# A change to a kernel

A Trainium2 kernel in raw Bass. Each change is traced through the code before it is run; then its result is given, and at the end why.

## The inputs

From the reference program:

~~~python
kernel_name = 'mk_conv_preact_d4_conv_nchw128_r2_4c5b57'
~~~

The reference program's inputs, by name, type and shape:

~~~text
x: float32 [16, 64, 32, 32]
L0_conv_W_in: float32 [128, 64]
L0_conv_conv_w: float32 [64, 1, 4]
L0_conv_conv_b: float32 [64]
L0_conv_W_xproj: float32 [8, 64]
L0_conv_W_dt: float32 [64, 4]
L0_conv_b_dt: float32 [64]
L0_conv_A_log: float32 [64, 2]
L0_conv_D_param: float32 [64]
L0_conv_W_out: float32 [64, 64]
L0_conv_ln_g: float32 [64]
L0_conv_ln_b: float32 [64]
L1_conv_gamma: float32 [64]
L1_conv_beta: float32 [64]
L1_conv_w_lbp: float32 [64, 64, 3, 3]
L1_conv_w_1x1: float32 [64, 64, 1, 1]
L1_conv_b_1x1: float32 [64]
L2_conv_w1: float32 [32, 64]
L2_conv_b1: float32 [32]
L2_conv_a1: float32 []
L2_conv_w2: float32 [32, 64]
L2_conv_b2: float32 [32]
L2_conv_a2: float32 []
L2_conv_wa: float32 [64, 64]
L2_conv_ba: float32 [64]
L2_conv_aa: float32 []
L3_conv_theta_s: float32 [64, 2]
L3_conv_w_dw: float32 [64]
L3_conv_w_pw: float32 [64, 64]
~~~

## The kernel

This version passes the check below. Parts that the changes do not touch are left out, as marked.

~~~python
import numpy as np
import concourse.bass as bass
from concourse import mybir
from concourse.alu_op_type import AluOpType as ALU
from contextlib import ExitStack
F32 = mybir.dt.float32
F32R = mybir.dt.float32r
BF16 = mybir.dt.bfloat16
ACT = mybir.ActivationFunctionType
AX = mybir.AxisListType
P = 128
IMAGES, C, HH, WW = 16, 64, 32, 32
L = HH * WW
HALF = L // 2
PAIRS = IMAGES // 2
# ... lines 16 to 22 left out
MATS = (["e12", "batch", "mean64", "wout"] + ["bc%d" % n for n in range(2 * STATE)]
        + ["w11", "wpw", "wa", "ba", "ident"])
# ... lines 25 to 44 left out
    def link(self, ins):
        self.k += 1
        ins.then_inc(self.sem, 1)
        self.eng.wait_ge(self.sem, self.base + self.k)
# ... lines 49 to 55 left out
def need(eng, sem, value):
    if not (isinstance(value, int) and value <= 0):
        eng.wait_ge(sem, value)
# ... lines 59 to 62 left out
def build(nc, x, pack, out):
    with ExitStack() as ctx:
        def sb(name, shape, dt=F32):
            return ctx.enter_context(nc.sbuf_tensor(name, shape, dt))
        X = sb("X", [P, PAIRS, L])
        W = sb("W", [P, NPACK])
        RA = sb("RA", [P, PAIRS, L])
# ... lines 70 to 78 left out
        IB = sb("IB", [P, P], BF16)
        PS = ctx.enter_context(nc.psum_tensor("PS", [P, 8, HALF], F32))
        def mat(name, w=P):
            return W[:, OFF[name]:OFF[name] + w]
        def col(name, n=P):
            return W[0:n, OFF[name]:OFF[name] + 1]
        def bank(n):
            return PS[:, n, :]
        def two(n):
            return PS[:, n:n + 2, :].rearrange("p a b -> p (a b)")
        def pair(t, p):
            if isinstance(p, int):
                return t[:, p, :]
            return t[:, bass.ds(p, 1), :].rearrange("p a n -> p (a n)")
        def half(t, p, h):
            if isinstance(p, int):
                return t[:, p, h * HALF:(h + 1) * HALF]
            return t[:, bass.ds(p, 1), h * HALF:(h + 1) * HALF].rearrange("p a n -> p (a n)")
# ... lines 97 to 133 left out
        XS = RA
# ... lines 135 to 142 left out
        tE = temp(0)
        tU = temp(1)
        tM = temp(2)
# ... lines 146 to 171 left out
              for t in (RB[:, 8 * L:10 * L], RB[:, 10 * L:12 * L], EX)]
        V = [v.rearrange("p (c m) -> p c m", c=CHUNKS)
             for v in (RA[:, 4, :], RB[:, 12 * L:13 * L], RB[:, 13 * L:14 * L])]
        GB = [RB[:, 14 * L:15 * L], RA[:, 5, :], RA[:, 6, :]]
        OT = [RA[:, 7, 0:HALF], RA[:, 7, HALF:L]]
        EQ, EF = [[RA[:, i, h * HALF:(h + 1) * HALF] for h in range(2)] for i in (0, 2)]
        ZEARLY = [R[:, i * L:(i + 1) * L] for i in (5, 6)]
        ZLATE = [WS[:, i, :] for i in range(2)]
        def parts_of(q):
            return ZEARLY if isinstance(q, int) and q < 2 else ZLATE
        def product(p, h):
            return bank(7 if isinstance(p, int) and (p, h) == (PAIRS - 1, 1) else 5)
        SLOTS1 = 9
        FILLS = {5: (3, 7), 6: (0, 12), 7: (0, 13)}
        def fills_at(p, slot):
            first, count = FILLS[p]
            start = sum(c for q, (_, c) in FILLS.items() if q < p)
            return [start + j for j in range(count) if first + j * (SLOTS1 - first) // count == slot]
        STEPS = [(0, 0), (1, 0), (0, 1), (1, 1)] + [(j, par) for j in range(2, CHUNKS) for par in range(2)]
        LAST = [2, 3] + list(range(5, 2 * CHUNKS, 2))
        NMOVES = 12
        CG = 16
        D = RB[:, 0:PAIRS * L].rearrange("p (c g) -> p c g", c=C)
        AM = [[RB[:, PAIRS * L + (2 * n + a) * CG * P:PAIRS * L + (2 * n + a + 1) * CG * P]
               .rearrange("p (c m) -> p c m", c=CG) for a in range(2)] for n in range(2)]
        D1 = [EX[:, i * HALF:(i + 1) * HALF] for i in range(2)]
        HAT = [EX[:, i * HALF:(i + 1) * HALF].rearrange("p (c y) -> p c y", c=CG) for i in range(4)]
        HATV = W[:, OFF["e12"]:OFF["e12"] + HALF].rearrange("p (c y) -> p c y", c=CG)
        HATP = W[:, OFF["bc0"]:OFF["bc0"] + HALF].rearrange("p (c y) -> p c y", c=CG)
        E = RA.rearrange("p b n -> p (b n)").rearrange("p (x g c) -> p x g c", g=4, c=C)
        S3 = RB[:, 0:PAIRS * L].rearrange("p (b n) -> p b n", b=PAIRS)
        IN_A, IN_B, IN_C, IN_D, GN1, BN1, GN2A, GN2B, GN3A, GN3B = range(10)
# ... lines 204 to 210 stand in the diff
            s_mm s_read m_ready
            mrow_mm m_copied t_mm p_ready pv_done first_added add_done add_dve sum_mm ln_sum rec_done acc_read x2_done
            g3_dve g3_act hat_done hat_pool am_zero am_dve am_act tr_mm tr_act tr_dve s1_mm s1_copied s2_mm s2_copied
            bk_mm bk_act bk_dve pw_mm res_done stored""".split()
        s = {n: ctx.enter_context(nc.semaphore(n)) for n in names}
        x_in = [ctx.enter_context(nc.semaphore("x_in%d" % p)) for p in range(PAIRS)]
        block = ctx.enter_context(nc.Block())
        xd = x.rearrange("(p two) c h w -> (two c) p (h w)", two=2)
        od = out.rearrange("(p two) c h w -> (two c) p (h w)", two=2)
        def transposed_out(copy, n):
            q, xb = divmod(n, 8)
            src = bank(2 + n % 4).rearrange("p (x a c) -> p x a c", x=4, a=2)
            dst = D.rearrange("p c (q a x) -> p q x a c", q=2, a=2)[:, q, 4 * xb:4 * xb + 4]
            for a in range(2):
                last = copy(dst[:, :, a], src[:, :, a])
            return last
        def back_out(copy, n):
            q, xb = divmod(n, 8)
            src = bank(n % 4).rearrange("p (x b y) -> p x b y", x=4, b=4)
            dst = S3[:, 4 * q:4 * q + 4, :].rearrange("p b (y x) -> p x b y", x=WW)[:, 4 * xb:4 * xb + 4]
            return copy(dst, src)
        @block.sync
        def _(sp):
            for p in range(PAIRS):
                sp.dma_start(X[:, p, :], xd[:, p, :]).then_inc(x_in[p], 16)
                if p == 0:
                    sp.dma_start(W[:, NLATE:NPACK], pack[:, NLATE:NPACK]).then_inc(s["packed_early"], 16)
            sp.dma_start(W[:, 0:NLATE], pack[:, 0:NLATE]).then_inc(s["packed"], 16)
            taps9 = pack[:, NPACK:NPACK + 9 * P].rearrange("p (t m) -> p t m", t=9)
            low_a, low_b = taps9[OF_A, :, 0:C], taps9[OF_B, :, C:P]
            sp.dma_start(WC[OF_A, 0:3], low_a[:, 0:3]).then_inc(s["wc_in"], 16)
            sp.dma_start(WC[OF_B, 0:3], low_b[:, 3:6]).then_inc(s["wc_in"], 16)
# ... lines 243 to 254 left out
            def stacked(q, b):
                need(sp, s["t_mm"], 32 * q - 64)
                if isinstance(q, int) and q == 2:
# ... lines 258 to 260 left out
                for src, places in ((zh, ((0, 32), (0, 64))), (zl, ((64,), (32,)))):
                    if src is zl:
# ... lines 263 to 292 left out
            for h in range(2):
                sp.wait_ge(s["res_done"], 2 * PAIRS - 1 + h)
                sp.dma_start(half(od, PAIRS - 1, h), half(X, PAIRS - 1, h)).then_inc(s["stored"], 16)
            sp.wait_ge(s["stored"], 16 * (PAIRS + 1))
        @block.vector
        def _(v):
            ch = Chain(v, s["dve_step"])
            link = ch.link
            def coefs_stat(lo=0, hi=PAIRS):
# ... lines 302 to 305 left out
                link(v.tensor_tensor(SQ[:, lo:hi], mean, mean, ALU.mult))
                v.tensor_tensor(var, var, SQ[:, lo:hi], ALU.add).then_inc(s["stat_ready"], 1)
            def coefs_var(nth, lo=0, hi=PAIRS):
                v.wait_ge(s["group_mm"], nth + 1)
                both = PS[:, 7, 0:2 * (hi - lo)].rearrange("p (a b) -> p a b", b=2)
                link(v.tensor_copy(GS[:, lo:hi, 0], both[:, :, 0]))
                link(v.tensor_tensor(SQ[:, lo:hi], both[:, :, 0], GS[:, lo:hi, 0], ALU.mult))
                v.scalar_tensor_tensor(VAR[:, lo:hi], both[:, :, 1], EPS, SQ[:, lo:hi], ALU.add, ALU.subtract)\
                    .then_inc(s["var_ready"], 1)
            def coefs_shift(nth, lo=0, hi=PAIRS):
# ... lines 316 to 319 left out
                v.scalar_tensor_tensor(SH[:, lo:hi], GS[:, lo:hi, 0], -1.0, SC[:, lo:hi], ALU.mult, ALU.mult)\
# ... lines 321 to 326 left out
            def stats(p, h):
                if isinstance(p, int):
                    return v.bn_stats(BST[:, p, h, :], half(X, p, h))
                return v.bn_stats(BST[:, bass.ds(p, 1), h, :].rearrange("p a k -> p (a k)"), half(X, p, h))
# ... lines 331 to 341 left out
            def taps(p, b):
                v.wait_ge(s["tap_done"], p + 1)
                xp = two(2 * b)
                for j in (1, 2, 3):
                    i = v.scalar_tensor_tensor(AC[b][:, j:L], xp[:, 0:L - j], col("cw%d" % (3 - j)),
                                               AC[b][:, j:L], ALU.mult, ALU.add)
# ... lines 348 to 370 left out
            taps(2, 0)
            coefs_var(IN_D, 6, PAIRS)
            taps(3, 1)
            coefs_shift(IN_D, 6, PAIRS)
            taps(4, 0)
            v.wait_ge(s["exp_a"], 1)
            link(v.tensor_scalar(ANEG, AEXP, -1.0, None, ALU.mult))
            taps(5, 1)
            v.wait_ge(s["wdt_mm"], 1)
            v.tensor_copy(WDT[:, :], PS[:, 6, 0:P]).then_inc(s["setup_done"], 1)
            taps(6, 0)
            taps(7, 1)
            v.wait_ge(s["packed"], 16)
            link(v.tensor_copy(IB[:, :], mat("ident")))
            for par in range(2):
                q = slice(par * C, (par + 1) * C)
                o = slice(OFF["wout"] + par * C, OFF["wout"] + (par + 1) * C)
                link(v.tensor_reduce(MEANO[q], W[q, o], AX.X, ALU.add))
                link(v.tensor_scalar(MEANO[q], MEANO[q], 1.0 / C, None, ALU.mult))
                i = v.tensor_scalar(W[q, o], W[q, o], MEANO[q], None, ALU.subtract)
                if par:
                    i.then_inc(s["wout_done"], 1)
                else:
                    link(i)
            v.wait_ge(s["prelu_in"], 6 * 16)
            link(v.tensor_scalar(OMA, A12, -1.0, 1.0, ALU.mult, ALU.add))
            link(v.tensor_tensor(AB, A12, B12, ALU.mult))
            link(v.tensor_scalar(mat("wpw"), mat("wpw"), col("wdw"), None, ALU.mult))
            def soft(p, h):
                n = 2 * p + h
                v.wait_ge(s["u_done"], n + 1)
                v.scalar_tensor_tensor(tE[h], bank(0), -1.0, tE[h], ALU.add, ALU.subtract)\
# ... lines 403 to 409 stand in the diff
            def scan(p, h):
                n = 2 * p + h
                v.wait_ge(s["b_read"], n + 1)
                v.wait_ge(s["da_done"], n + 1)
                for j in range(STATE):
                    first = 0.0 if h == 0 else tB[0][j][:, HALF - 1:HALF]
                    i = v.tensor_tensor_scan(tB[h][j], tA[h][j], bank(1 + j), first, ALU.mult, ALU.add)
                i.then_inc(s["scan_done"], 1)
            def outputs(p, h):
                n = 2 * p + h
                v.wait_ge(s["scan_done"], n + 1)
                v.wait_ge(s["c_mm"], n + 1)
                v.tensor_tensor(tAB[h], PS[:, 3:5, :], tBB[h], ALU.mult).then_inc(s["c_read"], 1)
            def skip(p, h):
                n = 2 * p + h
                v.wait_ge(s["c_read"], n + 1)
                v.scalar_tensor_tensor(tA[h][0], half(XS, p, h), col("dpar"), tA[h][0], ALU.mult, ALU.add)\
                    .then_inc(s["hc_done"], 1)
            def norm(p, h):
                n = 2 * p + h
                v.wait_ge(s["r_done"], n + 1)
                v.tensor_tensor(product(p, h), product(p, h), tR[h], ALU.mult).then_inc(s["normed0"], 1)
            def residual0(p, h):
                n = 2 * p + h
                v.wait_ge(s["normed0"], n + 1)
                v.scalar_tensor_tensor(half(X, p, h), product(p, h), col("lng"), half(X, p, h), ALU.mult, ALU.add)\
                    .then_inc(s["blk0_done"], 1)
            def output_last():
                v.wait_ge(s["hc_done"], 2 * PAIRS)
                v.wait_ge(s["o_mm"], 2 * PAIRS - 2)
                link(v.tensor_tensor(tY[1], tA[1][0], tA[1][1], ALU.add))
                v.tensor_tensor(tY[1], tY[1], half(ZS, PAIRS - 1, 1), ALU.mult).then_inc(s["y_last"], 1)
            def turn(p, h, lead=True, lag=True, tail=False):
                inputs(p, h)
                scan(p, h)
                outputs(p, h)
                skip(p, h)
                if tail:
                    output_last()
                if lead:
                    soft(p + 1, h)
                if lag:
                    norm(*before(p, h))
# ... lines 453 to 460 stand in the diff
                turn(p, 1)
            turn(PAIRS - 1, 0, lead=False)
            turn(PAIRS - 1, 1, lead=False, tail=True)
            norm(PAIRS - 1, 1)
            residual0(PAIRS - 1, 1)
            v.wait_ge(s["sums_done"], 2 * PAIRS)
            v.tensor_tensor(MV, XSUM[:, :, 0, :], XSUM[:, :, 1, :], ALU.add).then_inc(s["stat_ready"], 1)
            coefs_var(GN1)
            coefs_shift(GN1)
            b0, b1 = BM[:, 0, :], BM[:, 1, :]
            link(v.tensor_tensor(MV, MV, SC.unsqueeze(2).to_broadcast([P, PAIRS, 2]), ALU.mult))
            v.tensor_tensor(b1, MV[:, :, 1], SC, ALU.mult)
            link(v.tensor_tensor(b0, MV[:, :, 0], SH, ALU.add))
            link(v.tensor_tensor(SQ, b0, MV[:, :, 0], ALU.add))
            link(v.tensor_tensor(SQ, SQ, SH, ALU.mult))
            link(v.tensor_tensor(b1, b1, SQ, ALU.add))
            v.tensor_reduce(BS, BM, AX.X, ALU.add).then_inc(s["stat_ready"], 1)
            v.wait_ge(s["group_mm"], BN1 + 1)
            mean, msq = PS[:, 7, 0:1], PS[:, 7, 1:2]
            link(v.tensor_copy(BT[:, 0:1], mean))
            link(v.tensor_tensor(BT[:, 2:3], mean, BT[:, 0:1], ALU.mult))
            v.scalar_tensor_tensor(BT[:, 3:4], msq, EPS, BT[:, 2:3], ALU.add, ALU.subtract)\
                .then_inc(s["var_ready"], 1)
            link(v.tensor_scalar(SHG, SH, BT[:, 0:1], col("gamma"), ALU.subtract, ALU.mult))
            v.wait_ge(s["root_done"], BN1 + 1 - GN1)
            v.tensor_scalar(SB, SC, BT[:, 4:5], col("gamma"), ALU.mult, ALU.mult)
            v.tensor_scalar(TB, SHG, BT[:, 4:5], col("beta"), ALU.mult, ALU.add).then_inc(s["coef_ready"], 1)
            v.wait_ge(s["coef_ready"], BN1 + 1)
            def relu(p, b, h):
                v.wait_ge(s["moved_odd" if p % 2 else "moved_even"], 64 * (p // 2) + 64)
                q = slice(h * HALF, (h + 1) * HALF)
                v.wait_ge(s["conv_mm"], 2 * p + h + 1)
                v.scalar_tensor_tensor(YF[b][:, q], bank(h), 0.0, GF[b][:, q], ALU.max, ALU.add)\
                    .then_inc(s["y1_done"], 1)
            def add_half(p, h, first=4):
                v.wait_ge(s["w1_mm"], 2 * p + h + 1)
                v.scalar_tensor_tensor(half(X, p, h), bank(first + h), col("b11"), half(X, p, h),
# ... lines 498 to 505 left out
            def operands(q, h):
# ... lines 507 to 509 left out
                v.scalar_tensor_tensor(EF[h], bank(6 + h), OMA, EQ[h], ALU.mult, ALU.add).then_inc(s["zf_done"], 1)
            def biased(q, c):
                v.wait_ge(s["asm_mm"], 2 * q + c + 1)
                ba = mat("ba").unsqueeze(1).to_broadcast([P, CHUNKS // 2, P])
# ... lines 514 to 517 left out
            def negative(q, b, c):
                v.wait_ge(s["asm_done"], 2 * q + c + 1)
                v.tensor_scalar(v_chunks(b, c), bank(6 + c), 0.0, col("aa"), ALU.min, ALU.mult)\
# ... lines 521 to 539 left out
            def scaled(p, h):
                v.wait_ge(s["acc_read"], 2 * p + h + 1)
                v.wait_ge(s["rec_done"], 2 * p + h + 1)
                link(v.tensor_tensor(bank(6 + h), bank(6 + h), OT[h], ALU.mult))
            def residual(p, h):
                v.tensor_tensor(half(X, p, h), bank(6 + h), half(X, p, h), ALU.add).then_inc(s["x2_done"], 1)
# ... lines 546 to 551 left out
            def attend(p, b, lead=True, lag=True, v0=9, extra={}):
                for n in range(2 * CHUNKS):
# ... lines 554 to 573 left out
                    if lag:
# ... lines 575 to 582 left out
            v.tensor_scalar(inner(UB[0])[OF_B], X[OF_B, 0, :].rearrange("p (y x) -> p y x", y=HH),
                            SB[OF_B, 0:1], TB[OF_B, 0:1], ALU.mult, ALU.add).then_inc(s["ub_first"], 1)
# ... lines 585 to 625 left out
            attend(0, 0, lag=False, v0=7, extra={1: lambda: add_half(7, 0, 0), 2: lambda: add_half(7, 1, 0),
# ... lines 627 to 632 left out
            grid = mat("grid", WW).unsqueeze(1).to_broadcast([P, CG, WW])
            def hat(g, a):
                w = HAT[2 * min(g, 1) + a]
                tv = mat(("thy", "thx")[a], C)[:, g * CG:(g + 1) * CG].unsqueeze(2).to_broadcast([P, CG, WW])
                link(v.tensor_tensor(HATV, grid, tv, ALU.add))
                link(v.tensor_scalar(w, HATV, -1.0, 1.0, ALU.mult, ALU.add))
# ... lines 639 to 650 left out
            def normed3(p):
                v.tensor_scalar(G3[:, p, :], X[:, p, :], SC[:, p:p + 1], SH[:, p:p + 1], ALU.mult, ALU.add)\
# ... lines 653 to 701 left out
                if n in (0, 1):
                    place(1, (2 * n, 2 * n + 1))
                if n in (2, 7):
                    hat(2 + n // 7, 1)
                if n in (5, 6, 9, 10):
                    at = 2 * (n % 4 - 1)
                    place(1 + n // 4, (at, at + 1))
            for n in range(1, 16, 2):
                v.wait_ge(s["bk_mm"], n + 1)
                back_out(v.tensor_copy, n).then_inc(s["bk_dve"], 1)
            with v.Fori(0, PAIRS // 2) as k:
                for j in range(4):
                    v.wait_ge(s["pw_mm"], 4 * k + j + 1)
                    v.tensor_tensor(half(X, 2 * k + j // 2, j % 2), bank(4 + j),
                                    half(X, 2 * k + j // 2, j % 2), ALU.add).then_inc(s["res_done"], 1)
        @block.scalar
        def _(a):
            act = a.activation
            ch = Chain(a, s["act_step"])
            link = ch.link
            a.wait_ge(s["packed_early"], 16)
            act(AEXP, W[:, OFF["al0"]:OFF["al0"] + STATE], ACT.Exp).then_inc(s["exp_a"], 1)
            a.preload_act_table_set("silu_and_others")
            def first(p, b):
                a.wait_ge(s["xz_mm"], 2 * p + 1)
                need(a, s["silux_done"], p - 1)
                act(AC[b], two(2 * b), ACT.Identity, bias=col("cb"), scale=col("cw3")).then_inc(s["tap_done"], 1)
                a.wait_ge(s["xz_mm"], 2 * p + 2)
                act(pair(ZS, p), two(4), ACT.Silu).then_inc(s["siluz_done"], 1)
            def second(p, b):
                a.wait_ge(s["taps_done"], p + 1)
                act(pair(XS, p), AC[b], ACT.Silu).then_inc(s["silux_done"], 1)
# ... lines 734 to 743 stand in the diff
                a.wait_ge(s["dta_read"], n + 1)
                act(tE[h], tE[h], ACT.Exp, scale=-1.0).then_inc(s["e_done"], 1)
                a.wait_ge(s["e_done"], n + 1)
                need(a, s["nd_done"], n)
                need(a, s["ln_done"], n)
                act(bank(0), tE[h], ACT.Identity, bias=ONE).then_inc(s["u_done"], 1)
            first(0, 0)
            first(1, 1)
            second(0, 0)
            with a.Fori(1, PAIRS // 2) as k:
                first(2 * k, 0)
                second(2 * k - 1, 1)
                first(2 * k + 1, 1)
                second(2 * k, 0)
            a.wait_ge(s["silux_done"], PAIRS - 1)
            soft_parts(0, 0)
            second(PAIRS - 1, 1)
            a.preload_act_table_set("natural_log_exp_and_others")
            a.wait_ge(s["setup_done"], 1)
            def soft_log(p, h):
                n = 2 * p + h
                a.wait_ge(s["nd_done"], n + 1)
                need(a, s["b_read"], n - 1)
# ... lines 767 to 773 stand in the diff
                i.then_inc(s["da_done"], 1)
            def square(p, h):
                n = 2 * p + h
                a.wait_ge(s["o_mm"], n + 1)
                need(a, s["v_mm"], n - 1)
                act(tQ[h], product(p, h), ACT.Square).then_inc(s["sq_done"], 1)
            def inverse_sd(p, h):
                n = 2 * p + h
                a.wait_ge(s["v_mm"], n + 1)
                need(a, s["blk0_done"], n - 1)
                link(act(tR[h], bank(6), ACT.Ln, bias=EPSC))
                act(tR[h], tR[h], ACT.Exp, scale=-0.5).then_inc(s["r_done"], 1)
            def root(nth, lo=0, hi=PAIRS):
                a.wait_ge(s["var_ready"], nth + 1)
                src, dst = (BT[:, 3:4], BT[:, 4:5]) if nth == BN1 else (VAR[:, lo:hi], SC[:, lo:hi])
                link(act(dst, src, ACT.Ln))
                act(dst, dst, ACT.Exp, scale=-0.5).then_inc(s["root_done"], 1)
            def sums0(p, h):
                a.wait_ge(s["blk0_done"], 2 * p + h + 1)
                for k, (dead, func) in enumerate(((XS, ACT.Copy), (ZS, ACT.Square))):
                    if isinstance(p, int):
                        total = XSUM[:, p, h, k:k + 1]
                    else:
                        total = XSUM[:, bass.ds(p, 1), h, k:k + 1].rearrange("p a k -> p (a k)")
                    i = act(half(dead, p, h), half(X, p, h), func, scale=(1.0 / L, 1.0 / 32)[k], accum_out=total)
                i.then_inc(s["sums_done"], 1)
            def turn(p, h, lead=True, lag=True):
                if lag:
                    square(*before(p, h))
                if lead:
                    soft_parts(p + 1, h)
                    soft(p + 1, h)
                if lag:
                    inverse_sd(*before(p, h))
                if lead or h == 0:
                    grow(*after(p, h))
                if lead:
                    soft_log(p + 1, h)
                if not isinstance(p, int) or p > 0:
                    sums0(p - 1, h)
            soft(0, 0)
# ... lines 815 to 822 stand in the diff
            turn(1, 1)
            with a.Fori(2, PAIRS - 1) as p:
                ch.enter(p - 2, 2)
                turn(p, 0)
                turn(p, 1)
                ch.leave(PAIRS - 3)
            turn(PAIRS - 1, 0, lead=False)
            turn(PAIRS - 1, 1, lead=False)
            square(PAIRS - 1, 1)
            inverse_sd(PAIRS - 1, 1)
            sums0(PAIRS - 1, 0)
            sums0(PAIRS - 1, 1)
            root(GN1)
            root(BN1)
            def shifts(p):
                b = p % 2
                rows = slice(PW, PW * PW)
                to = slice(0, (PW - 1) * PW)
                for u, done, src, dst in ((UA, "ua_done", OF_A, OF_B), (UB, "ub_done", OF_B, OF_A)):
                    flat = u[b].rearrange("p a c -> p (a c)")
                    a.wait_ge(s[done], p + 1 if done == "ua_done" else p)
                    a.dma_start(flat[dst, to], flat[src, rows])\
                        .then_inc(s["shifted_odd" if b else "shifted_even"], 16)
            def natural(p, u, of, done):
                need(a, s["conv_mm"], 2 * p - 2)
                act(inner(u[p % 2])[of], X[of, p, :].rearrange("p (y x) -> p y x", y=HH), ACT.Identity,
                    scale=SB[of, p:p + 1], bias=TB[of, p:p + 1]).then_inc(s[done], 1)
            a.wait_ge(s["edges_done"], 3)
            a.wait_ge(s["coef_ready"], BN1 + 1)
            natural(0, UA, OF_A, "ua_done")
            for p in range(1, 6):
                natural(p, UA, OF_A, "ua_done")
                natural(p, UB, OF_B, "ub_done")
# ... lines 856 to 872 left out
            def probs(p, n):
                j, par = STEPS[n]
                slot = PT[j % SLOTS][par]
                if par == 0:
# ... lines 877 to 879 left out
                    elif isinstance(p, int) and p == PAIRS - 1 and j >= SLOTS + 2:
# ... lines 881 to 886 left out
            def max_rows(q, b, par):
                for h in range(2):
                    a.wait_ge(s["mrow_mm"], 4 * q + 2 * par + h + 1)
                    act(stack(b, par, 0)[96:98, h * HALF:(h + 1) * HALF], PS[96:98, 6 + h, :],
                        ACT.Copy).then_inc(s["m_copied"], 1)
            def product_out(p, h):
                a.wait_ge(s["pv_done"], 2 * CHUNKS * p + 2 * CHUNKS - 1 + h)
                if isinstance(p, int) and p == PAIRS - 1:
# ... lines 895 to 902 left out
            def attend(p, b, lead=True, lag=True, extra={}):
                for n in range(2 * CHUNKS):
# ... lines 905 to 913 left out
                    if n == 3:
                        if lag:
# ... lines 916 to 918 left out
                    if n == 4:
                        if lead:
                            relu_part(p + 2, 1)
                        if lag:
# ... lines 923 to 926 left out
                    if n in (6, 7) and lag:
# ... lines 928 to 939 left out
            attend(0, 0, lag=False, extra={15: lambda: root(GN2B, 3, PAIRS)})
# ... lines 941 to 990 left out
        def _(g):
# ... lines 992 to 997 left out
            def normal(p):
                need(g, s["xz_mm"], 2 * p - 2)
                g.tensor_scalar(G[p % 2], X[:, p, :], SC[:, p:p + 1], SH[:, p:p + 1], ALU.mult, ALU.add)\
                    .then_inc(s["g_ready"], 1)
            def add_bias(p):
                g.wait_ge(s["g_ready"], p + 1)
                g.tensor_scalar(X[:, p, :], X[:, p, :], 1.0, col("lnb"), ALU.mult, ALU.add).then_inc(s["xb_done"], 1)
            power(IN_A, 0, 1)
            g.wait_ge(s["coef_ready"], IN_A + 1)
            normal(0)
            power(IN_B, 1, 3)
            g.wait_ge(s["coef_ready"], IN_B + 1)
            normal(1)
            add_bias(0)
            normal(2)
            power(IN_C, 3, 6)
            add_bias(1)
            g.wait_ge(s["coef_ready"], IN_C + 1)
            normal(3)
            add_bias(2)
            normal(4)
            power(IN_D, 6, PAIRS)
            add_bias(3)
            normal(5)
            add_bias(4)
            g.wait_ge(s["coef_ready"], IN_D + 1)
            normal(6)
            add_bias(5)
            normal(7)
            add_bias(6)
            add_bias(7)
            def soft(p, h):
                n = 2 * p + h
                g.wait_ge(s["ln_done"], n + 1)
# ... lines 1032 to 1038 stand in the diff
                g.wait_ge(s["hc_done"], n + 1)
                need(g, s["o_mm"], n - 1)
                link(g.tensor_tensor(tY[h], tA[h][0], tA[h][1], ALU.add))
# ... lines 1042 to 1048 stand in the diff
            output(0, 1)
            soft(1, 1)
            output(1, 0)
            with g.Fori(2, PAIRS) as p:
                ch.enter(p - 2, 4)
                soft(p, 0)
                output(p - 1, 1)
                soft(p, 1)
                output(p, 0)
                ch.leave(PAIRS - 2)
            g.wait_ge(s["sums_done"], 10)
            for edge in (PLANES[:, :, 0, :], PLANES[:, :, PW - 1, :], PLANES[:, :, 1:PW - 1, 0:PW:PW - 1]):
                g.memset(edge, 0.0).then_inc(s["edges_done"], 1)
            g.wait_ge(s["coef_ready"], BN1 + 1)
            def g1(p):
                need(g, s["moved_odd" if p % 2 else "moved_even"], 64 * (p // 2))
                g.tensor_scalar(GI[p % 2], X[:, p, :], SC[:, p:p + 1], SH[:, p:p + 1], ALU.mult, ALU.add)\
                    .then_inc(s["g1_ready"], 1)
            for p in range(5):
                g1(p)
            def normed(q):
                need(g, s["asm_mm"], 2 * q - 4)
                m = min(q, PAIRS - 1)
                g.tensor_scalar(GB[q % 3], X[:, m, :], SC[:, m:m + 1], SH[:, m:m + 1], ALU.mult, ALU.add)\
                    .then_inc(s["gb_ready"], 1)
            def low_z(q):
                for h in range(2):
                    g.wait_ge(s["hi_done"], 2 * q + h + 1)
                    if h == 0:
                        need(g, s["stack_in"], 16 * NMOVES * q)
                    cols = slice(h * HALF, (h + 1) * HALF)
                    zh, zl = parts_of(q)
                    g.tensor_tensor(zl[:, cols], EF[h], zh[:, cols], ALU.subtract).then_inc(s["lo_done"], 1)
# ... lines 1082 to 1129 left out
            grid = mat("grid", WW).unsqueeze(1).to_broadcast([P, CG, WW])
# ... lines 1131 to 1135 left out
            for gr in (2, 3):
                tv = mat("thy", C)[:, gr * CG:(gr + 1) * CG].unsqueeze(2).to_broadcast([P, CG, WW])
                g.wait_ge(s["am_act"], 4 * gr)
                link(g.tensor_tensor(HATP, grid, tv, ALU.add))
                link(g.tensor_scalar(HAT[2], HATP, 0.0, 1.0, ALU.min, ALU.mult))
                link(g.tensor_scalar(HATP, HATP, 0.0, 1.0, ALU.max, ALU.mult))
                g.tensor_tensor(HAT[2], HAT[2], HATP, ALU.subtract).then_inc(s["hat_pool"], 1)
                g.wait_ge(s["hat_pool"], gr - 1)
        @block.tensor
        def _(t):
            mm = t.matmul
            def group(nth, lo=0, hi=PAIRS):
                t.wait_ge(s["stat_ready"], nth + 1)
                if nth == BN1:
                    i = mm(PS[:, 7, 0:2], mat("batch"), BS)
                else:
                    i = mm(PS[:, 7, 0:2 * (hi - lo)], mat("pairs"), MV[:, lo:hi].rearrange("p a b -> p (a b)"))
                i.then_inc(s["group_mm"], 1)
            def project_x(p):
# ... lines 1155 to 1157 left out
                for h in range(2):
                    i = mm(bank(2 * b + h), mat("winx"), G[b][:, h * HALF:(h + 1) * HALF])
                i.then_inc(s["xz_mm"], 1)
            def project_z(p):
                b = p % 2
                need(t, s["siluz_done"], p)
                for h in range(2):
                    i = mm(bank(4 + h), mat("winz"), G[b][:, h * HALF:(h + 1) * HALF])
# ... lines 1166 to 1182 left out
            mm(PS[:, 6, 0:P], W[0:2 * RANK, OFF["dtl"]:OFF["dtl"] + P],
# ... lines 1184 to 1187 left out
            t.wait_ge(s["setup_done"], 1)
            t.wait_ge(s["silux_done"], 1)
            def dt(p, h):
                n = 2 * p + h
                need(t, s["dt_read"], n)
                mm(bank(7), WDT[:, :], half(XS, p, h)).then_inc(s["dt_mm"], 1)
            def states(p, h, o):
                n = 2 * p + h
                need(t, s["c_read" if o else "scan_done"], n)
                for j in range(STATE):
                    i = mm(bank(1 + 2 * o + j), mat("bc%d" % (2 * o + j)), half(XS, p, h))
                i.then_inc(s["c_mm" if o else "b_mm"], 1)
            def project_out(p, h):
                n = 2 * p + h
                if isinstance(p, int) and (p, h) == (PAIRS - 1, 1):
                    t.wait_ge(s["y_last"], 1)
                    t.wait_ge(s["dt_read"], 2 * PAIRS)
                else:
                    t.wait_ge(s["y_done"], n + 1)
                    need(t, s["blk0_done"], n)
                mm(product(p, h), mat("wout"), tY[h]).then_inc(s["o_mm"], 1)
            def variance(p, h):
                n = 2 * p + h
                t.wait_ge(s["sq_done"], n + 1)
                need(t, s["r_done"], n)
                mm(bank(6), mat("mean64"), tQ[h]).then_inc(s["v_mm"], 1)
            def turn(p, h, lead=True, lag=True):
                if lead:
                    dt(p + 1, h)
                if lag:
                    project_out(*before(p, h))
                    variance(*before(p, h))
# ... lines 1220 to 1233 stand in the diff
                turn(p, 0)
# ... lines 1235 to 1254 stand in the diff
                return PS[h * C:(h + 1) * C, k, :].rearrange("p (y x) -> p y x", y=BAND)
            def rows01(p, k, dx):
                u = (UA, UB)[k][p % 2]
                for h in range(2):
                    y = slice(h * BAND, (h + 1) * BAND)
                    i = mm(conv_out(k, h), WC[:, 3 * k + dx, :], u[:, y, dx:dx + WW],
                           start=(k == 0 and dx == 0), stop=(k == 1 and dx == 2))
                return i
            def rows2(p, dx):
                for k, (u, of) in enumerate(((UA, OF_A), (UB, OF_B))):
                    for h in range(2):
                        y = h * BAND + 2
                        i = mm(conv_out(k, h), WC[of, 6 + dx, :], u[p % 2][of, y:y + BAND, dx:dx + WW],
                               start=(k == 1 and dx == 0), stop=(k == 0 and dx == 2))
                return i
            def first_pair(tap):
                for k, (u, of) in enumerate(((UA, OF_A), (UB, OF_B))):
                    dy, dx = divmod(tap, 3)
                    at = tap if dy == 2 else 3 * ((dy + k) % 2) + dx
                    for h in range(2):
                        y = h * BAND + dy
                        i = mm(conv_out(k, h), WC[of, at, :], u[0][of, y:y + BAND, dx:dx + WW],
                               start=(tap == 0), stop=(tap == 8))
                    if tap == 8:
                        i.then_inc(s["conv_mm"], 1)
            def pointwise(p, b, first=4):
                t.wait_ge(s["y1_done"], 2 * p + 2)
                need(t, s["x1_done"], 2 * p)
                for h, rows in enumerate((OF_A, OF_B)):
                    for k in range(2):
                        i = mm(PS[k * C:(k + 1) * C, first + h, :], mat("w11")[rows, h * C:(h + 1) * C],
                               YF[b][rows, k * HALF:(k + 1) * HALF])
# ... lines 1287 to 1304 left out
            def operands_free(q):
                t.wait_ge(s["gb_ready"], q + 1)
                if isinstance(q, int) and q < 2:
# ... lines 1308 to 1310 left out
            def operands(q, b):
                for par, rows in enumerate((OF_A, OF_B)):
                    for h in range(2):
                        i = mm(PS[h * C:(h + 1) * C, 6 + par, :], WE[rows, :], GB[b][rows, h * HALF:(h + 1) * HALF])
                    i.then_inc(s["z_mm"], 1)
            def values(q, b, h):
                if isinstance(q, int) and q < 2:
# ... lines 1318 to 1320 left out
                for c in range(CHUNKS // 2):
                    at = h * HALF + c * P
                    i = mm(PS[:, 6 + h, c * P:(c + 1) * P], GB[b][:, at:at + P], mat("wa"))
                i.then_inc(s["asm_mm"], 1)
            def rows(q, b, n, h):
# ... lines 1326 to 1329 left out
                mm(bank(2 + h), stack(b, par, 0)[0:96, tile * P:(tile + 1) * P],
                   stack(b, par, 1)[0:96, h * HALF:(h + 1) * HALF]).then_inc(s["s_mm"], 1)
            def max_rows(q, par):
# ... lines 1333 to 1335 left out
                for h in range(2):
                    if par:
                        t.wait_ge(s["m_copied"], 4 * q + h + 1)
                    for c in range(4):
                        i = mm(PS[96:98, 6 + h, c * P:(c + 1) * P], MB[:, par, 4 * h + c, :], IB[:, :])
                    i.then_inc(s["mrow_mm"], 1)
            def scores(p, b, n):
# ... lines 1343 to 1345 left out
                for h in range(2):
                    need(t, s["p_ready"], 32 * p + 2 * n + h - 1)
                    mm(bank(4 + h), stack(b, par, 1)[0:98, j * P:(j + 1) * P],
                       stack(b, par, 0)[0:98, h * HALF:(h + 1) * HALF]).then_inc(s["t_mm"], 1)
            def products(p, b, j, h):
                if h == 0:
                    t.wait_ge(s["p_ready"], 32 * p + 2 * LAST[j] + 2)
                if j == 0:
                    if isinstance(p, int) and p == 0:
# ... lines 1355 to 1357 left out
                for par in range(2):
                    i = mm(PS[par * C:(par + 1) * C, h, :], V[b][:, j, par * C:(par + 1) * C],
# ... lines 1360 to 1362 left out
            def sums(p, b, h):
                if h == 0 and not (isinstance(p, int) and p == PAIRS - 1):
                    t.wait_ge(s["add_done"], 6 * p + 6)
                if isinstance(p, int) and p == PAIRS - 1:
                    t.wait_ge(s["add_dve"], 6)
                    t.wait_ge(s["x2_done"], 2 * p)
                elif isinstance(p, int) and p == PAIRS - 2:
# ... lines 1370 to 1373 left out
                for par in range(2):
                    i = mm(PS[par * C:(par + 1) * C, 6 + h, :], mat("ones", C),
# ... lines 1376 to 1379 left out
            def attend(p, b, lead=True, lag=True, first=False):
                for n in range(2 * CHUNKS):
# ... lines 1382 to 1393 left out
                    elif lag:
# ... lines 1395 to 1400 left out
                    if n in (5, 6) and lag:
# ... lines 1402 to 1428 left out
            attend(0, 0, lag=False, first=True)
# ... lines 1430 to 1440 left out
            for n in range(16):
# ... lines 1442 to 1454 left out
                for c in range(4):
                    xx = 4 * xb + c
                    src = G3[:, 4 * q:4 * q + 4, :].rearrange("p b (y x) -> p x (b y)", x=WW)[:, xx]
                    i = t.transpose(PS[:, 2 + n % 4, c * P:(c + 1) * P], src, mat("ident"))
                i.then_inc(s["tr_mm"], 1)
            def shift_y(n):
# ... lines 1461 to 1464 left out
                for c in range(4):
                    ch = 4 * n + c
                    i = mm(PS[:, n % 2, c * P:(c + 1) * P], D[:, ch, :], AM[ch // CG % 2][0][:, ch % CG, :])
                i.then_inc(s["s1_mm"], 1)
            def shift_x(n):
# ... lines 1470 to 1473 left out
                for c in range(4):
                    ch = 4 * n + c
                    i = mm(PS[:, 2 + n % 2, c * P:(c + 1) * P], D1[n % 2][:, c * P:(c + 1) * P],
# ... lines 1477 to 1487 left out
            for n in range(16):
# ... lines 1489 to 1491 left out
                for c in range(4):
                    xx = 4 * xb + c
                    src = E[:, xx, 2 * q:2 * q + 2, :].rearrange("p a c -> p (a c)")
                    i = t.transpose(PS[:, n % 4, c * P:(c + 1) * P], src, mat("ident"))
# ... lines 1496 to 1498 left out
            for j in range(4):
                mm(bank(4 + j), mat("wpw"), half(S3, j // 2, j % 2)).then_inc(s["pw_mm"], 1)
            with t.Fori(1, PAIRS // 2) as k:
                for j in range(4):
                    t.wait_ge(s["res_done"], 4 * k + j - 3)
                    mm(bank(4 + j), mat("wpw"), half(S3, 2 * k + j // 2, j % 2)).then_inc(s["pw_mm"], 1)
def _packed(w):
    pack = np.zeros((P, NPACK + 9 * P), np.float32)
    def both(name, m):
        for par in range(2):
            o = (name if isinstance(name, int) else OFF[name]) + par * C
# ... lines 1510 to 1548 left out
    pack[:, OFF["ident"]:OFF["ident"] + P] = np.eye(P)
# ... lines 1550 to 1552 left out
def kernel(**inputs):
    import concourse.bacc as bacc
    from concourse.bass_utils import run_bass_kernel_spmd
    w = {k: np.asarray(v) for k, v in inputs.items()}
# ... lines 1557 to 1562 left out
~~~

## The check

Each version is built for the chip and then run in the instruction-level simulator with its race detector on. The run must end, and the outputs must be finite and agree with the reference within bounds. A version can fail by a data race, a semaphore race, a deadlock, NaN or inf, wrong values, a read of memory that it has not written, or a refusal by the build. The simulator fills memory that was never written with NaN and refuses most reads of bytes that still belong to an earlier tile. The race detector takes semaphore waits and drains, with what follows from them, as order. Queue order serves between TensorE's matmuls and transposes, except in the row-tile case below; on another engine it does not order a compute instruction's write after an earlier compute instruction's read, whatever the distance. It also counts as data races, when nothing orders them, two engines on one PSUM bank and 32-partition quadrant, reads included; two matmuls from different row tiles of one tiling mode into one bank and quadrant; and two Pool instructions in which different Q7 cores both read or both write the same 16 partitions, the cores being counted from each operand's start partition. A wait on an engine's compute instruction covers its earlier compute instructions. Most reads of SBUF or PSUM bytes last written under another tensor's name are refused, padding included.

## Change 1, to the kernel above

~~~diff
--- before.py
+++ after.py
@@ -204,7 +204,7 @@
         names = """packed_early packed wc_in prelu_in edges_done exp_a wdt_mm wout_done setup_done dve_step act_step pool_step
             stat_ready group_mm var_ready pow_done root_done coef_ready
             g_ready xb_done xz_mm tap_done taps_done silux_done siluz_done
-            dt_mm b_mm c_mm o_mm v_mm e_done dta_read u_done dt_read nd_done ln_done dt_done dtx_done
+            dt_mm b_mm c_mm o_mm v_mm e_done dta_read u_done dt_read nd_done ln_done dt_first dtx_first dt_done dtx_done
             b_read da_done scan_done c_read hc_done y_done y_last sq_done r_done normed0 blk0_done sums_done
             g1_ready ua_done ub_first ub_done shifted_even shifted_odd moved_even moved_odd conv_mm y1_done w1_mm x1_done
             minus_done gb_ready z_mm z_read zf_done hi_done lo_done stack_in asm_mm asm_done v_part v_done
@@ -403,7 +403,10 @@
                     .then_inc(s["nd_done"], 1)
             def inputs(p, h):
                 n = 2 * p + h
-                v.wait_ge(s["dtx_done"], n + 1)
+                if isinstance(p, int) and n == 0:
+                    v.wait_ge(s["dtx_first"], 1)
+                else:
+                    v.wait_ge(s["dtx_done"], n)
                 v.wait_ge(s["b_mm"], n + 1)
                 both = tU[h].unsqueeze(1).to_broadcast([P, STATE, HALF])
                 v.tensor_tensor(PS[:, 1:3, :], PS[:, 1:3, :], both, ALU.mult).then_inc(s["b_read"], 1)
@@ -453,8 +456,19 @@
                     residual0(*before(p, h))
             v.wait_ge(s["xb_done"], PAIRS)
             soft(0, 0)
+            v.wait_ge(s["ln_done"], 1)
+            v.wait_ge(s["dt_read"], 1)
+            link(v.tensor_tensor(tM[0], tM[0], tU[0], ALU.add))
+            v.tensor_tensor(tM[0], tM[0], tE[0], ALU.subtract).then_inc(s["dt_first"], 1)
+            v.wait_ge(s["dt_first"], 1)
+            v.wait_ge(s["silux_done"], PAIRS)
+            v.tensor_tensor(tU[0], tM[0], half(XS, 0, 0), ALU.mult).then_inc(s["dtx_first"], 1)
+            inputs(0, 0)
             soft(0, 1)
-            turn(0, 0, lag=False)
+            scan(0, 0)
+            outputs(0, 0)
+            skip(0, 0)
+            soft(1, 0)
             turn(0, 1)
             with v.Fori(1, PAIRS - 1) as p:
                 turn(p, 0)
@@ -734,10 +748,14 @@
             def soft_parts(p, h):
                 n = 2 * p + h
                 a.wait_ge(s["dt_mm"], n + 1)
-                need(a, s["dt_done"], n - 1)
+                if isinstance(p, int) and n == 2:
+                    a.wait_ge(s["dt_first"], 1)
+                need(a, s["dt_done"], n - 2)
                 act(tE[h], bank(7), ACT.Abs, bias=col("bdt")).then_inc(s["dta_read"], 1)
                 need(a, s["da_done"], n - 1)
-                need(a, s["dtx_done"], n - 1)
+                if isinstance(p, int) and n == 2:
+                    a.wait_ge(s["dtx_first"], 1)
+                need(a, s["dtx_done"], n - 2)
                 act(tM[h], bank(7), ACT.Relu, bias=col("bdt")).then_inc(s["dt_read"], 1)
             def soft(p, h):
                 n = 2 * p + h
@@ -767,7 +785,10 @@
                 act(tU[h], bank(0), ACT.Ln).then_inc(s["ln_done"], 1)
             def grow(p, h):
                 n = 2 * p + h
-                a.wait_ge(s["dt_done"], n + 1)
+                if isinstance(p, int) and n == 0:
+                    a.wait_ge(s["dt_first"], 1)
+                else:
+                    a.wait_ge(s["dt_done"], n)
                 need(a, s["y_done"], n - 1)
                 for j in range(STATE):
                     i = act(tA[h][j], tM[h], ACT.Exp, scale=ANEG[:, j:j + 1])
@@ -815,8 +836,8 @@
             soft_log(0, 0)
             soft_parts(0, 1)
             soft(0, 1)
+            grow(0, 0)
             soft_log(0, 1)
-            grow(0, 0)
             turn(0, 0, lag=False)
             turn(0, 1)
             turn(1, 0)
@@ -1032,7 +1053,7 @@
                 g.wait_ge(s["dt_read"], n + 1)
                 link(g.tensor_tensor(tM[h], tM[h], tU[h], ALU.add))
                 g.tensor_tensor(tM[h], tM[h], tE[h], ALU.subtract).then_inc(s["dt_done"], 1)
-                g.wait_ge(s["dt_done"], n + 1)
+                g.wait_ge(s["dt_done"], n)
                 g.tensor_tensor(tU[h], tM[h], half(XS, p, h), ALU.mult).then_inc(s["dtx_done"], 1)
             def output(p, h):
                 n = 2 * p + h
@@ -1042,7 +1063,6 @@
                 g.tensor_tensor(tY[h], tY[h], half(ZS, p, h), ALU.mult).then_inc(s["y_done"], 1)
             g.wait_ge(s["silux_done"], PAIRS)
             g.wait_ge(s["siluz_done"], PAIRS)
-            soft(0, 0)
             soft(0, 1)
             output(0, 0)
             soft(1, 0)
@@ -1220,14 +1240,21 @@
                 if lead or h == 0:
                     states(*after(p, h), 0)
                     states(*after(p, h), 1)
+            def idle(n, b):
+                for k in range(n):
+                    mm(PS[:, b, (k % 4) * P:(k % 4 + 1) * P], IB[:, :], IB[:, :])
             dt(0, 0)
+            idle(44, 6)
             t.wait_ge(s["taps_done"], PAIRS)
             t.wait_ge(s["siluz_done"], PAIRS)
             states(0, 0, 0)
             dt(0, 1)
             states(0, 0, 1)
             t.wait_ge(s["silux_done"], PAIRS)
-            turn(0, 0, lag=False)
+            dt(1, 0)
+            idle(36, 6)
+            states(0, 1, 0)
+            states(0, 1, 1)
             t.wait_ge(s["wout_done"], 1)
             turn(0, 1)
             with t.Fori(1, PAIRS - 1) as p:
@@ -1235,20 +1262,17 @@
                 turn(p, 1)
             turn(PAIRS - 1, 0, lead=False)
             turn(PAIRS - 1, 1, lead=False)
-            def idle(n):
-                for k in range(n):
-                    mm(PS[:, 0, (k % 4) * P:(k % 4 + 1) * P], IB[:, :], IB[:, :])
             t.wait_ge(s["nd_done"], 2 * PAIRS)
             t.wait_ge(s["ln_done"], 2 * PAIRS)
-            idle(32)
+            idle(32, 0)
             project_out(PAIRS - 1, 1)
-            idle(8)
+            idle(8, 0)
             variance(PAIRS - 1, 1)
-            idle(72)
+            idle(72, 0)
             group(GN1)
-            idle(28)
+            idle(28, 0)
             group(BN1)
-            idle(32)
+            idle(32, 0)
             t.wait_ge(s["coef_ready"], BN1 + 1)
             BAND = HH // 2
             def conv_out(k, h):
~~~

### Trace

1. The diff, hunk by hunk.
 - Names: adds semaphores `dt_first`, `dtx_first`.
 - Vector `inputs`: waits `dtx_first` 1 for n=0, else `dtx_done` n.
 - Vector lead-in: computes tM[0], tU[0] for half 0 itself, then inputs(0,0), soft(0,1), scan, outputs, skip, soft(1,0).
 - Scalar `soft_parts`: thresholds n-2 on `dt_done` and `dtx_done`, with the new semaphores at n=2.
 - Scalar `grow`: `dt_first` at n=0, else `dt_done` n.
 - Scalar lead-in: grow(0,0) moves before soft_log(0,1).
 - Pool `soft`: self-wait becomes `dt_done` n; the call soft(0,0) is removed.
 - Tensor lead-in: `idle(n, b)` is defined earlier; idle(44, 6) comes after dt(0,0), idle(36, 6) after dt(1,0), and turn(0,0) is written out.
 - Tensor tail: idle takes bank 0 explicitly.

2. Semaphore counts on Pool. The first call is now soft(0,1), n=1: one `dt_done` increment, then `wait_ge(dt_done, 1)`. soft(1,0), n=2, brings 2 and waits for 2. In the Fori at p=2, h=0, n=4 the calls so far are n=1..4, so the count is 4 against a wait of 4. At the last trip, n=15, the count is 15. The threshold equals the number of increments throughout.

3. Is the Pool chain upset by dropping one link? soft and output each contain one printed link, so a trip of soft, output, soft, output has four, matching `ch.enter(p - 2, 4)`. The removed call lies before the loop and lowers the Python count k by one together with the real increments. These agree.

4. Scalar reuse of tE and tM. For n=2, tE[0] was read by the Vector subtract that increments `dt_first`; the wait on it is present. tM[0] was last read by the Vector multiply into tU[0] (`dtx_first` 1) and by grow(0,0), covered by `da_done` n-1 = 1. For n=3, tE[1] was read by Pool half 1, whose `dt_done` is 1, and n-2 = 1. For n=15 the need is 13, the number that half 13 brings. These are exact.

5. New Vector operations. `tM[0]` comes from scalar under `dt_read` 1, `tU[0]` from scalar's Ln under `ln_done` 1. The add is linked before the subtract, `dt_first` is waited before the multiply, and `silux_done` 8 covers XS. inputs(0,0) waits `dtx_first` 1, and `b_mm` 1 comes from states(0,0,0). All are SBUF float tensors of one shape, legal on Vector.

6. Does the new order deadlock? Scalar: soft_log(0,0) needs `nd_done` 1, from Vector soft(0,0). Vector then does its dt work. Scalar's soft_parts(0,1) and soft(0,1) need dt_mm 2 and `ln_done` 1, both reachable. grow(0,0) waits `dt_first` 1, which needs only `ln_done` and `dt_read`. Vector soft(0,1) waits `u_done` 2, already on its way. Tensor: states(0,0,0), dt(0,1) with `dt_read` 1, states(0,0,1), dt(1,0) with `dt_read` 2, then states(0,1,0) after `scan_done` 1. Vector's scan(0,0) waits `da_done` 1 from grow(0,0). There is no cycle.

7. Bank 6 under idle. Its earlier reader is `v.tensor_copy(WDT[:, :], PS[:, 6, 0:P])`, which increments `setup_done`, and Tensor waits for that before dt(0,0). The next reader of bank 6 is scalar's Ln in inverse_sd(0,0), after `v_mm` 1, which follows both idles in Tensor's program order. The Trainium skill's PSUM page says matmuls complete in order, so that reader cannot meet an idle write. variance rewrites the whole bank.

8. The operand of idle: `mm(PS[:, b, ...], IB[:, :], IB[:, :])`. Who writes IB first? The printed writer is Vector's `link(v.tensor_copy(IB[:, :], mat("ident")))`. Its position in the Vector queue is: taps(5,1), WDT copy with `setup_done`, taps(6,0), taps(7,1), `wait_ge(packed, 16)`, then the IB copy. IB is its own SBUF tensor, `sb("IB", [P, P], BF16)`.

9. What does Tensor hold at idle(44, 6)? The printed waits before it are `setup_done` 1 and `silux_done` 1. The first is raised two taps calls before the IB copy; the second comes from pair 0. dt(0,0) adds only `need(dt_read, 0)`, which emits nothing. The waits `taps_done` 8 and `siluz_done` 8 come after the idle, and even `taps_done` 8 precedes the IB copy. Nothing printed orders the copy before these matmuls. Some Tensor lines before `setup_done` are left out, but the printed placement offers no wait that covers the copy.

10. Timing. After `setup_done`, Vector still runs taps(6,0) and taps(7,1), at least three 1024-column `scalar_tensor_tensor` operations each, reading PSUM. At one element a cycle and 0.96 GHz that is over 1 µs an operation, so over 6 µs. The cold rate of a 128-column matmul is about 107 ns, so 44 of them take about 4.7 µs, starting once `setup_done` and dt(0,0) pass. At least the first of them reads IB while it still has never been written.

11. idle(36, 6) for comparison. dt(1,0) waits `dt_read` 2; scalar raises it after soft_log(0,0), which waited `nd_done` 1; Vector's soft(0,0) stands after the linked IB copy. That idle is ordered, as are the tail idles behind `nd_done` 16.

12. Ranking. The counts, the new Vector work and the bank use hold. The fault is idle(44, 6): its 88 operand reads take IB before any write. The same pair is also an unordered read against a later Vector write, which a race report could name. The read comes first in time and meets never-written bytes on the expected schedule, so the forecast is a refusal for reading unwritten memory, with the data race as the nearest rival.

Verdict before the run: it reads memory that it has not written, or goes out of bounds (chance of passing: 4 in 100).

### Result

The version read memory that it had not written, or went out of bounds.

~~~text
RuntimeError: Attempt to read data for sbuf tensor IB (id: 18) accessed memory that's uninitialized
~~~

## Trying a fix

Steps 8 and 9 found this fault: `IB` in the message is the bf16 operand of `idle(44, 6)`, which Tensor reaches with only `setup_done` 1 and `silux_done` 1. Both can be met before Vector's copy of `ident`. Copying `IB` ahead of the `setup_done` increment orders it and leaves the idle in place.

~~~diff
--- before.py
+++ after.py
@@ -378,9 +378,9 @@
             taps(5, 1)
             v.wait_ge(s["wdt_mm"], 1)
+            v.wait_ge(s["packed"], 16)
+            link(v.tensor_copy(IB[:, :], mat("ident")))
             v.tensor_copy(WDT[:, :], PS[:, 6, 0:P]).then_inc(s["setup_done"], 1)
             taps(6, 0)
             taps(7, 1)
-            v.wait_ge(s["packed"], 16)
-            link(v.tensor_copy(IB[:, :], mat("ident")))
             for par in range(2):
                 q = slice(par * C, (par + 1) * C)
~~~

The linked copy now finishes before the `setup_done` increment that Tensor awaits, so every idle reads a written `IB`. The moved wait is for a DMA that Sync issues without a compute wait, so it closes no cycle, and the link count is unchanged. Later reads of `W` still follow `packed`. The remaining risk is a race in the reordered lead-in that the early stop hid, perhaps through overlapping temporaries in left-out lines. Chance of passing: 84 in 100.

The patched version passed the check.

The run confirms that `IB` is written before Tensor's first idle; the patched version was not run on a chip. The patch cures the fault and keeps all of the change. Its cost: `taps(6, 0)`, `taps(7, 1)` and every waiter on `setup_done` now also stand behind the `IB` copy. No other printed idle needs mending, since the later ones follow Vector's `soft(0, 0)` or `nd_done` 16.

## Why change 1 failed

A semaphore raised by a compute instruction covers its engine's compute instructions up to the increment, and nothing that stands later in that queue. Before the change the printed matmuls on this operand were the tail idles behind `nd_done` 16, far past the copy, and those in Tensor's `max_rows`, which is defined after the tail idles in the same block.

On a chip the early matmuls would take stale bytes, but their products go to bank 6, which nothing printed reads before `variance(0, 0)` writes all its 512 columns. The objection is therefore the checker's only (not run).

The trace in hindsight. The forecast was right, and by the real cause; steps 8 and 9 decided it. One detail is false: step 10 says "at least three 1024-column" operations, but `AC[b][:, j:L]` for j = 1, 2, 3 gives 1023, 1022 and 1021 columns. At 0.96 GHz each still takes over 1.06 µs, so six exceed 6 µs and the conclusion stands. Step 9 set aside Tensor lines left out before `setup_done`; the message settles that they held no covering wait. Step 12's rival, the unordered read against Vector's later write, is the same pair, and the patched version orders it. The counts in steps 2 to 4 recompute, and the patched version keeps those lines.

To carry over. When filler matmuls are moved or added earlier in a kernel, find the first write of their operand and a wait on the Tensor queue that covers it. A wait raised by an earlier instruction of the writing engine does not cover a later copy.
